# A change to a kernel

A Trainium2 kernel in raw Bass. Each change is traced through the code before it is run; then its result is given, and at the end why.

## The inputs

From the reference program:

~~~python
kernel_name = 'mk_adaln_ffn_d2_seqx_r4_6e709a'
~~~

The reference program's inputs, by name, type and shape:

~~~text
x: float32 [4, 512, 512]
fside_BxSxS_0: float32 [4, 512, 512]
cond_512: float32 [4, 128]
L0_cond_w: float32 [512]
L0_cond_u: float32 [512]
L0_ffn_router_w: float32 [512, 8]
L0_ffn_gate_w: float32 [8, 512, 512]
L0_ffn_up_w: float32 [8, 512, 512]
L0_ffn_down_w: float32 [8, 512, 512]
L0_ffn_shared_gate_w: float32 [512, 512]
L0_ffn_shared_up_w: float32 [512, 512]
L0_ffn_shared_down_w: float32 [512, 512]
L1_cond_w: float32 [512]
L1_cond_u: float32 [512]
L1_ffn_w1: float32 [2048, 512]
L1_ffn_w2: float32 [512, 2048]
~~~

## The kernel

This version passes the check below. Parts that the changes do not touch are left out, as marked.

~~~python
from contextlib import ExitStack
import concourse.bass as bass
from concourse import mybir
F32 = mybir.dt.float32
BF16 = mybir.dt.bfloat16
I32 = mybir.dt.int32
U32 = mybir.dt.uint32
ALU = mybir.AluOpType
ACT = mybir.ActivationFunctionType
AX = mybir.AxisListType
P = 128
EXP30 = 10686474581524.463
MAGIC = 12582912.0
EPS = 1e-5
class Steps:
    def __init__(self, eng, sem):
        self.eng, self.sem, self.base, self.n = eng, sem, 0, 0
    def mark(self, ins):
        self.n += 1
        ins.then_inc(self.sem, 1)
    def settle(self):
        self.eng.wait_ge(self.sem, self.base + self.n)
    def enter(self, i, per, first=0):
        self.start, self.per = self.base + self.n, per
        self.base, self.n = i * per + (self.start - first * per), 0
    def leave(self, count):
        assert self.n == self.per, (self.n, self.per)
        self.base, self.n = self.start + count * self.per, 0
def build(nc, x, fside, cond, w0, u0, router_w, gate_w, up_w, down_w, sh_gate, sh_up, sh_down,
          w1c, u1c, w1, w2, out, slot_rows, slot_out):
    B, T, C = x.shape
    TD = cond.shape[1]
    E = router_w.shape[1]
    F = gate_w.shape[2]
    FF = w1.shape[0]
    KC = C // P
    KF = F // P
    KG = FF // P
    TQ = T // P
    NT = B * TQ
    NCH = B * KC
    NS = NT + E - 1
    STEPS_A = 25
    NU = 2 * NT
    WE = 3 * KC * F
# ... lines 46 to 53 left out
    def ytok_tiles(z):
        b, c = (z - 5) // 4, (z - 5) % 4
        if b == B - 1:
            return range(4 * b, 4 * b + 4) if c == 0 else ()
        return [4 * b + q for q in ((), (0,), (1, 2), (3,))[c]]
    def units_in_a(z):
        return range(2 * (z - 21), 2 * (z - 21) + 2) if z >= 21 else ()
    def units_at(s):
        return range(8 + 4 * (s - NT), 12 + 4 * (s - NT)) if NT <= s < NT + 6 else ()
    with ExitStack() as ctx:
        def sb(name, shape, dt=F32):
            return ctx.enter_context(nc.sbuf_tensor(name, shape, dt))
        def sem(name):
            return ctx.enter_context(nc.semaphore(name))
        resid = sb("resid", [P, NT * C])
        ytok = sb("ytok", [P, NT * C])
        r1tok = ytok
# ... lines 71 to 123 left out
        lgT = work[0:E, 7, :]
        lg = sb("lg", [P, NT, E])
        score = sb("score", [P, NT])
        rt = num[:, :, :].rearrange("p a (k t) -> p (a k) t", t=NT * E)
        rs = den[:, 0, 0:240].rearrange("p (k s) -> p k s", k=10)
        tabf = den[0:1, 1, 384:480].rearrange("p (a s) -> p a s", a=3)
        cmp3 = den[0:1, 1, 0:384].rearrange("p (a s e) -> p a s e", a=2, e=8)
        tabi = sb("tabi", [1, 3, 32], I32)
        pos = sb("pos", [P, NT], U32)
        wstat = sb("wstat", [P, 2, 16])
        wsum = sb("wsum", [P, 2])
        magic = sb("magic", [P, 1])
        posn = sb("posn", [P, 2], U32)
        wq = sb("wq", [P, 2, 8])
        sc = sb("sc", [P, 2, 16])
        bank = [ctx.enter_context(nc.psum_tensor(f"bank{i}", [P, 512], F32)) for i in range(8)]
        KPS, XPS, GPS, UPS, DPS, YPS, LPS, MPS = bank
        s_const = sem("s_const")
        s_par = sem("s_par")
        s_tf = sem("s_tf")
        s_f = [sem("s_f0"), sem("s_f1")]
        s_x = [sem("s_xin0"), sem("s_xin1")]
        s_ws = [sem("s_ws0"), sem("s_ws1")]
        s_wsh = sem("s_wsh")
        s_resid = sem("s_resid")
        s_zero = sem("s_zero")
        s_ktr = sem("s_ktr")
        s_xtr = sem("s_xtr")
        s_kexp = sem("s_kexp")
        s_kcopy = sem("s_kcopy")
        s_tx = sem("s_tx")
# ... lines 155 to 188 left out
        s_xetr = sem("s_xetr")
        s_xeT = sem("s_xeT")
        s_eg = sem("s_eg")
        s_eu = sem("s_eu")
        s_et = sem("s_et")
        s_eh = sem("s_eh")
        s_ehtr = sem("s_ehtr")
        s_ehT = sem("s_ehT")
        s_eo = sem("s_eo")
        s_oe = sem("s_oe")
        s_ost = [sem("s_ost0"), sem("s_ost1")]
        s_wr = [sem("s_wr0"), sem("s_wr1")]
        s_tern = sem("s_tern")
        s_wtr = sem("s_wtr")
        s_wT = sem("s_wT")
        s_alone = sem("s_alone")
        s_mo = [sem(f"s_mo{j}") for j in range(4)]
        s_x1 = sem("s_x1")
        s_t1 = sem("s_t1")
        s_q1 = sem("s_q1")
        s_q1tr = sem("s_q1tr")
        s_q1T = sem("s_q1T")
        s_hh = sem("s_hh")
        s_gelu = sem("s_gelu")
        s_sc1 = sem("s_sc1")
        s_y1 = sem("s_y1")
        s_amax = sem("s_amax")
        s_rnd = sem("s_rnd")
        s_q2 = sem("s_q2")
        s_q2tr = sem("s_q2tr")
        s_q2Ta = sem("s_q2Ta")
        s_q2Tv = sem("s_q2Tv")
        s_out = sem("s_out")
        s_fin = sem("s_fin")
        s_store = [sem("s_store0"), sem("s_store1")]
        s_vstep = sem("s_vstep")
        s_gstep = sem("s_gstep")
        s_astep = sem("s_astep")
        N_CONST = 13
        def late(a, n):
            return wexp[:, a * 512:(a + n) * 512]
        gel = late(0, 8).rearrange("p (a f) -> p a f", a=2)
        t1 = late(8, 2).rearrange("p (a c) -> p a c", a=2)
        y1 = late(10, 1)
        q1 = late(11, 1).bitcast(BF16).rearrange("p (a c) -> p a c", a=2)
        q1T = late(12, 1).bitcast(BF16).rearrange("p (a k t) -> p a k t", a=2, k=KC)
        q2 = late(13, 2).bitcast(BF16)
        q2T = late(15, 2).bitcast(BF16).rearrange("p (g t) -> p g t", g=KG)
        fin = late(17, 2).rearrange("p (a c) -> p a c", a=2)
        HPS = bank[0:4]
        QPS = bank[4][:, :].bitcast(BF16)
        TPS = [bank[5][:, :].bitcast(BF16), bank[6][:, :].bitcast(BF16)]
        OPS = bank[7]
        WPS = [KPS[:, :].bitcast(BF16), MPS[:, :].bitcast(BF16)]
        def route_1(dve, st, v_):
            def one(ins):
                st.mark(ins)
                st.settle()
            t_e = [P, NT, E]
            f = lambda k: rt[:, k, :].rearrange("p (t e) -> p t e", e=E)
            dve.wait_ge(s_lg, B)
            v_.tensor_reduce(score[:], lg[:, :, :], AX.X, ALU.max).then_inc(s_score, 1)
            dve.wait_ge(s_score, 1)
            st.mark(v_.tensor_tensor(out=f(0), in0=lg[:, :, :], in1=score[:].unsqueeze(2).to_broadcast(t_e),
                                     op=ALU.is_equal))
            st.settle()
# ... lines 255 to 261 left out
            def one(ins):
                st.mark(ins)
                st.settle()
# ... lines 265 to 301 left out
        def _(sp):
# ... lines 303 to 334 left out
            for e in range(E):
# ... lines 336 to 354 left out
                sp.wait_ge(s_wl, 48 * (e + 1))
            with sp.Fori(0, NT // 2) as i:
                for a in range(2):
                    sp.wait_ge(s_fin, i * 2 + (a + 2))
                    sp.dma_start(out_v[bass.ds(i * 2 + a, 1)].rearrange("o p c -> (o p) c"),
                                 fin[:, a]).then_inc(s_store[a], 16)
            for a in range(2):
                sp.wait_ge(s_store[a], 16 * (NT // 2 + 1))
        @block.gpsimd
        def _(pool):
            st = Steps(pool, s_gstep)
            g = nc.gpsimd
            g.memset(ident[:], 0.0).then_inc(s_const, 1)
# ... lines 368 to 370 left out
            g.memset(zero, 0.0).then_inc(s_const, 1)
            pool.wait_ge(s_const, 5)
            g.affine_select(out=ident[:], in_=ident[:], compare_op=ALU.not_equal, fill=1.0, base=0,
                            pattern=[[-1, P]], channel_multiplier=1).then_inc(s_const, 1)
            g.affine_select(out=upper, in_=ones[:], compare_op=ALU.is_gt, fill=0.0, base=0,
                            pattern=[[1, P]], channel_multiplier=-1).then_inc(s_const, 1)
            g.iota(iota_e[:], pattern=[[1, E]], base=-E, channel_multiplier=0,
                   allow_small_or_imprecise_dtypes=True).then_inc(s_const, 1)
            g.iota(iota_j[:], pattern=[[P, NT]], base=0, channel_multiplier=0,
                   allow_small_or_imprecise_dtypes=True).then_inc(s_const, 1)
            g.iota(iota_s[:], pattern=[[1, 24]], base=0, channel_multiplier=0,
                   allow_small_or_imprecise_dtypes=True).then_inc(s_const, 1)
            g.iota(sign_e[:], pattern=[[0, E // 2], [-2, 2]], base=1, channel_multiplier=0,
                   allow_small_or_imprecise_dtypes=True).then_inc(s_const, 1)
            g.memset(magic[:], MAGIC).then_inc(s_const, 1)
            pool.wait_ge(s_const, 6)
            g.tensor_copy(identb[:], ident[:]).then_inc(s_const, 1)
            def alone():
                pool.sem_inc(s_alone, 1)
            def products(n, p):
                pool.wait_ge(s_kexp, n + 1)
                g.tensor_tensor(out=ekv[:, p], in0=kk[:, p, 0], in1=ksb[:, p], op=ALU.mult).then_inc(s_pre, 1)
                pool.wait_ge(s_pre, n + 1)
                st.mark(g.tensor_tensor(out=ksb[:, p], in0=kk[:, p, 1], in1=ksb[:, p], op=ALU.mult))
            def sums(n, p):
                pool.wait_ge(s_comb, n + 1)
                st.settle()
                st.mark(g.tensor_tensor(out=den[:, p], in0=den[:, p], in1=kk[:, p, 1], op=ALU.add))
                st.settle()
                g.tensor_tensor(out=num[:, p], in0=num[:, p], in1=ksb[:, p], op=ALU.add).then_inc(s_nd, 1)
            for z in range(STEPS_A):
                if z < NCH:
                    products(z, z % 2)
                if 1 <= z <= NCH:
                    sums(z - 1, (z - 1) % 2)
                if z == 18:
                    pool.wait_ge(s_zero, 16 * (NS + 1))
                    pool.wait_ge(s_pos, 1)
                    for t in range(NT):
                        pool.wait_ge(s_scaled, t + 1)
                        g.indirect_dma_start(slot_rows[:, :],
                                             bass.IndirectOffsetOnAxis(ap=pos[:, t:t + 1], axis=0),
                                             ytok[:, t * C:(t + 1) * C], None).then_inc(s_scat, 16)
                if z >= 9:
                    m = z - 9
                    pool.wait_ge(s_dn, m + 1)
                    pool.wait_ge(s_resid, 16 * B)
                    g.tensor_tensor(out=resid[:, m * C:(m + 1) * C], in0=resid[:, m * C:(m + 1) * C],
                                    in1=dn_sb, op=ALU.add).then_inc(s_res, 1)
            for s in range(4):
                if s >= 1:
                    sums(NCH + s - 1, (s - 1) % 2)
                products(NCH + s, s % 2)
            with pool.Fori(1, 4) as i:
                st.enter(i, 4 * 2, 1)
                for c in range(KC):
                    sums(i * KC + (NCH + c - 1), (c + 1) % 2)
                    products(i * KC + (NCH + c), c % 2)
                st.leave(3)
            sums(2 * NCH - 1, 1)
            for a in range(2):
                pool.wait_ge(s_ost[a], 16 * ((NS + 1 - a) // 2 + 1))
            for t in range(NT + 3):
                if t < NT:
                    g.indirect_dma_start(resid[:, t * C:(t + 1) * C], None, slot_out[:, :],
                                         bass.IndirectOffsetOnAxis(ap=pos[:, t:t + 1], axis=0),
                                         compute_op=ALU.add).then_inc(s_mo[t % 4], 16)
                if t >= 3:
                    pool.wait_ge(s_mo[(t - 3) % 4], 16 * ((t - 3) // 4 + 1))
                    pool.sem_inc(s_x1, 1)
            with pool.Fori(0, NT // 2) as i:
                st.enter(i, 2)
                for a in range(2):
                    t = i * 2 + a
                    r = r1tok[:, bass.ds(t * C, C)]
                    pool.wait_ge(s_t1, t + 1)
                    st.mark(g.tensor_tensor(out=t1[:, a], in0=t1[:, a], in1=r, op=ALU.mult))
                    st.settle()
                    g.tensor_tensor(out=r, in0=r, in1=t1[:, a], op=ALU.add).then_inc(s_y1, 1)
                st.leave(NT // 2)
        @block.scalar
        def _(act):
            st = Steps(act, s_astep)
            a_ = nc.scalar.activation
            act.wait_ge(s_par, 96)
            act.wait_ge(s_tf, 1)
            a_(tf[:], dhalf[:], ACT.Sigmoid).then_inc(s_tf, 1)
            for l in range(2):
                st.mark(a_(ew[:, l], par[:, 2 * l], ACT.Exp))
            st.settle()
            a_(ew[:, :, :], ew[:, :, :], ACT.Exp, scale=-1.0).then_inc(s_tf, 1)
            def k_in(n, p):
                act.wait_ge(s_ktr, n + 1)
                if not isinstance(n, int) or n >= 2:
                    act.wait_ge(s_nd, n - 1)
                a_(ksb[:, p], KPS[:, :], ACT.Copy).then_inc(s_kcopy, 1)
                act.wait_ge(s_ukc, n + 1)
                a_(kk[:, p], kk[:, p], ACT.Exp).then_inc(s_kexp, 1)
            def r_out(n, b, c):
                act.wait_ge(s_rtr, n - (NCH - 1))
                act.wait_ge(s_scat, 16 * NT)
                a_(r1tok[:, bass.ds(b * (TQ * C), TQ * C)].rearrange("p (q c) -> p q c", q=TQ)
                   [:, :, c * P:(c + 1) * P], YPS[:, :].rearrange("p (q c) -> p q c", q=TQ),
                   ACT.Copy).then_inc(s_rev, 1)
            def x_tanh(n):
                act.wait_ge(s_xtr, n + 1)
                if n >= 2:
                    act.wait_ge(s_y, n - 1)
                a_(tx[:, n % 2], XPS[:, :], ACT.Tanh, scale=0.5).then_inc(s_tx, 1)
            for z in range(STEPS_A):
                if z < NCH:
# ... lines 482 to 484 left out
                    for j in range(2):
                        act.wait_ge(s_ws[j], 16 * (n + 1))
                        if n or j:
                            act.wait_ge(s_stat, 2 * n + j)
                        a_(junk, wstat_in[:, j], ACT.Square,
# ... lines 490 to 518 left out
                if z == 19:
                    act.wait_ge(s_sq, 1)
                    a_(wq[:, :, 1:2], wq[:, :, 0:1], ACT.Sqrt).then_inc(s_sq, 1)
            def xe_load(s, p):
                act.wait_ge(s_xetr, s + 1)
                act.dma_start(xe[:, p], rows_v[bass.ds(s, 1)].rearrange("o p c -> (o p) c")
                              ).then_inc(s_xe[p], 16)
            def xe_copy(s, p):
                act.wait_ge(s_xetr, s + 3)
                act.wait_ge(s_eu, s + 1)
                a_(xeT[:, p].rearrange("p k t -> p (k t)"), XPS[:, :], ACT.Copy).then_inc(s_xeT, 1)
            def e_tanh(s):
                act.wait_ge(s_eg, s + 1)
                act.wait_ge(s_eh, s + 1)
                a_(gtanh, GPS[:, :], ACT.Tanh, scale=0.5).then_inc(s_et, 1)
            def he_copy(s):
                act.wait_ge(s_ehtr, s + 2)
                act.wait_ge(s_eo, s + 1)
                a_(heT.rearrange("p k t -> p (k t)"), LPS[:, :], ACT.Copy).then_inc(s_ehT, 1)
            def o_copy(s, p, k):
                act.wait_ge(s_eo, s + 2)
                act.wait_ge(s_ost[p], k * 16 + 16)
                a_(oE[:, p], DPS[:, :], ACT.Copy).then_inc(s_oe, 1)
                act.wait_ge(s_oe, s + 2)
                act.dma_start(moe_v[bass.ds(s, 1)].rearrange("o p c -> (o p) c"), oE[:, p]
                              ).then_inc(s_ost[p], 16)
# ... lines 545 to 553 left out
            e_tanh(0)
            def e_step(s, p, k, chunk=None, ratio=None, fetch=True, last=False, units=()):
                if chunk:
                    n, b, c = chunk
# ... lines 558 to 565 left out
                for u in units[0:2]:
                    unit_load(u)
                if not last:
                    e_tanh(s + 1)
                if chunk:
# ... lines 571 to 577 left out
            def unit_load(u):
                act.wait_ge(s_tern, u - 1)
                src = w1_v[u] if u < NT else w2_v[(u - NT) // 4, :, (u - NT) % 4 * 512:((u - NT) % 4 + 1) * 512]
                act.dma_start(wraw_e[:, u % 2], src).then_inc(s_wr[u % 2], 16)
            for s in range(4):
                e_step(s, s % 2, s // 2, (NCH + s, 0, s), (NCH, 0, 0) if s == 3 else None)
            with act.Fori(1, 4) as i:
                for c in range(KC):
                    e_step(i * KC + c, c % 2, i * 2 + c // 2, (i * KC + (NCH + c), i, c),
                           (i * KC + (NCH + c - 3), i + (c + 1) // KC - 1, (c + 1) % KC))
            act.wait_ge(s_ktr, 2 * NCH)
            for s in range(NT, NS):
                n = NCH + s - 3
                e_step(s, s % 2, s // 2, None, (n, B - 1, n % KC) if n < 2 * NCH else None,
                       s + 2 < NS, s == NS - 1, units_at(s))
            def tanh_1(t, a):
                act.wait_ge(s_x1, t + 1)
                if not isinstance(t, int) or t >= 2:
                    act.wait_ge(s_y1, t - 1)
                a_(t1[:, a], resid[:, bass.ds(t * C, C)], ACT.Tanh, scale=0.5).then_inc(s_t1, 1)
            def q1T_copy(t, a):
                act.wait_ge(s_q1tr, t + 2)
                act.wait_ge(s_hh, t * 4 + 4)
                a_(q1T[:, a].rearrange("p k t -> p (k t)"), QPS[:, 0:512], ACT.Copy).then_inc(s_q1T, 1)
            def gelu(t, a, j):
                act.wait_ge(s_q2, t * 2 + 1)
                act.wait_ge(s_hh, t * 4 + (j + 9))
                a_(gel[:, a, j * 512:(j + 1) * 512], HPS[j][:, :], ACT.Gelu,
                   scale=sc[:, a, 4:5]).then_inc(s_gelu, 1)
            def scale_2(t, a):
                act.wait_ge(s_amax, t + 1)
                for h in range(2):
                    a_(gel[:, a, h * 1024:(h + 1) * 1024], gel[:, a, h * 1024:(h + 1) * 1024], ACT.Identity,
                       scale=sc[:, a, 6:7], bias=magic[:, 0:1]).then_inc(s_rnd, 1)
            def q2T_half(t):
                act.wait_ge(s_q2tr, t + 2)
                act.wait_ge(s_out, t + 1)
                a_(q2T[:, 0:8].rearrange("p g t -> p (g t)"), TPS[0], ACT.Copy).then_inc(s_q2Ta, 1)
            tanh_1(0, 0)
            tanh_1(1, 1)
            q1T_copy(0, 0)
            for j in range(4):
                gelu(0, 0, j)
            scale_2(0, 0)
            def step_1(t, a, more, most):
                if more:
                    q1T_copy(t + 1, 1 - a)
                    gelu(t + 1, 1 - a, 0)
                    gelu(t + 1, 1 - a, 1)
                q2T_half(t)
                if more:
                    gelu(t + 1, 1 - a, 2)
                    gelu(t + 1, 1 - a, 3)
                if most:
                    tanh_1(t + 2, a)
                if more:
                    scale_2(t + 1, 1 - a)
            with act.Fori(0, 7) as i:
                for a in range(2):
                    step_1(i * 2 + a, a, True, True)
            step_1(14, 0, True, False)
            step_1(15, 1, False, False)
        @block.tensor
        def _(pe):
            pe.sem_inc(s_xetr, 2)
            pe.sem_inc(s_eu, 2)
            pe.sem_inc(s_eh, 1)
            pe.sem_inc(s_ehtr, 1)
            pe.sem_inc(s_eo, 1)
            pe.wait_ge(s_const, N_CONST)
            mm, tr = nc.tensor.matmul, nc.tensor.transpose
            def four(out, src, idt, done):
                for q in range(4):
                    last = tr(out[:, q * P:(q + 1) * P], src(q), idt)
                last.then_inc(done, 1)
            def k_tr(n, p, count):
                pe.wait_ge(s_f[p], count)
                if not isinstance(n, int) or n >= 1:
                    pe.wait_ge(s_kcopy, n)
                four(KPS, lambda q: fk[:, p, q, :], ident[:], s_ktr)
            def r_tr(n, p):
                pe.wait_ge(s_y, n + 1)
                if not isinstance(n, int):
                    pe.wait_ge(s_rev, n - NCH)
                elif n > NCH:
                    pe.wait_ge(s_rev, n - NCH)
                four(YPS, lambda q: num[:, p, q * P:(q + 1) * P], ident[:], s_rtr)
            def w_tr(u):
                pe.wait_ge(s_tern, u + 1)
                if u >= 2:
                    pe.wait_ge(s_wT, u - 1)
                four(WPS[u % 2], lambda q: wtern[:, u % 2, q * P:(q + 1) * P], identb[:], s_wtr)
            for z in range(STEPS_A):
                if z < NCH:
# ... lines 672 to 674 left out
                    if n:
                        pe.wait_ge(s_tx, n)
                    four(XPS, lambda q: xk[:, n % 2, q, :], ident[:], s_xtr)
                if z >= 9:
                    m = z - 9
# ... lines 680 to 716 left out
                if z == 17:
                    pe.wait_ge(s_oh, 1)
                    mm(MPS[:, 128:256], upper, rt[:, 5, :], start=True, stop=True)
                    mm(MPS[:, 256:384], ones[:], rt[:, 5, :], start=True, stop=True).then_inc(s_cum, 1)
                if z == 18:
                    pe.wait_ge(s_wsum, 1)
                    mm(MPS[:, 384:386], ones[:], wsum[:], start=True, stop=True).then_inc(s_wtot, 1)
                for u in units_in_a(z):
                    w_tr(u)
            def e_in(s, p, k):
                pe.wait_ge(s_xe[p], k * 16 + 16)
                if not isinstance(s, int) or s >= 1:
                    pe.wait_ge(s_xeT, s)
                four(XPS, lambda q: xe[:, p, q * P:(q + 1) * P], ident[:], s_xetr)
            def e_gate_up(s, p):
                loads = pe.value_load(tabi[0:1, 0, bass.ds(s, 1)], min_val=48, max_val=48 * E)
                at = pe.value_load(tabi[0:1, 1, bass.ds(s, 1)], min_val=0, max_val=WE)
                pe.wait_ge(s_wl, loads)
                pe.wait_ge(s_xeT, s + 1)
                pe.wait_ge(s_eh, s + 1)
                for m_, ps, done in ((0, GPS, s_eg), (1, UPS, s_eu)):
                    for k in range(KC):
                        last = mm(ps[:, :], xeT[:, p, k, :], wexp[:, bass.ds(at + (m_ * KC + k) * F, F)],
                                  start=k == 0, stop=k == KC - 1)
                    last.then_inc(done, 1)
            def e_h(s, p):
                pe.wait_ge(s_eh, s + 2)
                pe.wait_ge(s_ehT, s + 1)
                four(LPS, lambda q: hE[p][:, q * P:(q + 1) * P], ident[:], s_ehtr)
            def e_down(s):
                at = pe.value_load(tabi[0:1, 1, bass.ds(s, 1)], min_val=0, max_val=WE)
                pe.wait_ge(s_ehT, s + 2)
                pe.wait_ge(s_oe, s + 1)
                for j in range(KF):
                    last = mm(DPS[:, :], heT[:, j, :], wexp[:, bass.ds(at + (2 * KC + j) * F, F)],
                              start=j == 0, stop=j == KF - 1)
                last.then_inc(s_eo, 1)
# ... lines 754 to 757 left out
            pe.wait_ge(s_wT, 8)
            def e_step(s, p, k, chunk=None, ratio=None, fetch=True, last=False, units=()):
                if ratio is not None:
                    r_tr(*ratio)
                if not last:
                    e_gate_up(s + 1, 1 - p)
                if chunk:
# ... lines 765 to 773 left out
            for s in range(4):
                e_step(s, s % 2, s // 2, (NCH + s, s % 2, 16 * ((NCH + s) // 2 + 1)),
                       (NCH, 0) if s == 3 else None)
            with pe.Fori(1, 4) as i:
                for c in range(KC):
                    e_step(i * KC + c, c % 2, i * 2 + c // 2,
                           (i * KC + (NCH + c), c % 2, i * 32 + 16 * ((NCH + c) // 2 + 1)),
                           (i * KC + (NCH + c - 3), (c + 1) % 2))
            for s in range(NT, NS):
                n = NCH + s - 3
                e_step(s, s % 2, s // 2, None, (n, n % 2) if n < 2 * NCH else None,
                       s + 2 < NS, s == NS - 1, units_at(s))
            def q1_tr(t, a):
                pe.wait_ge(s_q1, t + 1)
                pe.wait_ge(s_q1T, t + 1)
                four(QPS, lambda q: q1[:, a, q * P:(q + 1) * P], identb[:], s_q1tr)
                pe.wait_ge(s_q1T, t + 2)
            def hidden(t, a, j):
                pe.wait_ge(s_gelu, t * 4 + (j + 1))
                for k in range(KC):
                    last = mm(HPS[j][:, :], q1T[:, a, k, :], w1T[:, k, j * 512:(j + 1) * 512],
                              start=k == 0, stop=k == KC - 1)
                last.then_inc(s_hh, 1)
            def q2_tr(t):
                pe.wait_ge(s_q2, t * 2 + 6)
                pe.wait_ge(s_q2Ta, t + 1)
                pe.wait_ge(s_q2Tv, t + 1)
                for g in range(KG):
                    last = tr(TPS[g // 8][:, g % 8 * P:(g % 8 + 1) * P], q2[:, g * P:(g + 1) * P], identb[:])
                last.then_inc(s_q2tr, 1)
            def result(t):
                pe.wait_ge(s_q2Ta, t + 2)
                pe.wait_ge(s_q2Tv, t + 2)
                pe.wait_ge(s_fin, t + 1)
                for g in range(KG):
                    last = mm(OPS[:, :], q2T[:, g, :], w2T[:, g, :], start=g == 0, stop=g == KG - 1)
                last.then_inc(s_out, 1)
            pe.wait_ge(s_wT, NU)
            q1_tr(0, 0)
            for j in range(4):
                hidden(0, 0, j)
            def step_1(t, a, more):
                if more:
                    q1_tr(t + 1, 1 - a)
                    hidden(t + 1, 1 - a, 0)
                    hidden(t + 1, 1 - a, 1)
                q2_tr(t)
                if more:
                    hidden(t + 1, 1 - a, 2)
                    hidden(t + 1, 1 - a, 3)
                result(t)
            with pe.Fori(0, 7) as i:
                for a in range(2):
                    step_1(i * 2 + a, a, True)
            step_1(14, 0, True)
            step_1(15, 1, False)
        @block.vector
        def _(dve):
            st = Steps(dve, s_vstep)
            v_ = nc.vector
            for s_, k in ((s_q1tr, 1), (s_q1T, 1), (s_hh, 8), (s_gelu, 4), (s_q2, 4),
                          (s_q2tr, 1), (s_q2Ta, 1), (s_q2Tv, 1), (s_out, 1), (s_fin, 1),
                          (s_store[0], 16), (s_store[1], 16)):
                dve.sem_inc(s_, k)
            dve.wait_ge(s_par, 96)
            v_.tensor_reduce(dhalf[:], cnd, AX.X, ALU.add).then_inc(s_tf, 1)
            dve.wait_ge(s_tf, 3)
            st.mark(v_.tensor_scalar(dhalf[:], tf[:], 0.5, 0.5, ALU.mult, ALU.add))
            st.mark(v_.tensor_scalar(osh[:], tf[:], 0.1, 0.4, ALU.mult, ALU.add))
            st.settle()
            for l in range(2):
                for c in range(KC):
                    st.mark(v_.tensor_scalar(dec[:, l, c, :], dhalf[:], ew[:, l, c:c + 1], None, ALU.mult))
            st.settle()
            dve.wait_ge(s_const, N_CONST)
            def guards(n, p, l, c):
                dve.wait_ge(s_kcopy, n + 1)
                st.mark(v_.tensor_scalar(kk[:, p, 0], ksb[:, p], 30.0, None, ALU.min))
                v_.tensor_scalar(kk[:, p, 1], ksb[:, p], par[:, 2 * l + 1, c:c + 1], 30.0,
                                 ALU.add, ALU.min).then_inc(s_ukc, 1)
            def scans(n, p, l, c, b):
                dve.wait_ge(s_pre, n + 1)
                if not isinstance(n, int) or n >= 1:
                    dve.wait_ge(s_comb, n)
                if not isinstance(n, int) or n >= 2:
                    dve.wait_ge(s_y, n - 1)
                if not isinstance(n, int) or n >= NCH + 2:
                    dve.wait_ge(s_rtr, n - (NCH + 1))
                d1 = dec[:, l, c, bass.ds(b, 1)]
                d = d1.to_broadcast([P, T])
                for sums_, bwd, src in ((den, bwd_d, kk[:, p, 0]), (num, bwd_n, ekv[:, p])):
                    st.mark(v_.tensor_tensor_scan(sums_[:, p], d, src, 0.0, ALU.mult, ALU.add))
                    st.mark(v_.tensor_tensor_scan(bwd[:, 0:T][:, ::-1], d, src[:, ::-1], 0.0,
                                                  ALU.mult, ALU.add))
                st.settle()
                st.mark(v_.scalar_tensor_tensor(out=den[:, p], in0=bwd_d[:, 1:T + 1], scalar=d1,
                                                in1=den[:, p], op0=ALU.mult, op1=ALU.add))
                st.settle()
                v_.scalar_tensor_tensor(out=num[:, p], in0=bwd_n[:, 1:T + 1], scalar=d1,
                                        in1=num[:, p], op0=ALU.mult, op1=ALU.add).then_inc(s_comb, 1)
            def ratio(n, p, l, b):
                dve.wait_ge(s_nd, n + 1)
                st.mark(v_.tensor_scalar(den[:, p], den[:, p], 1e-8, None, ALU.max))
                st.settle()
                st.mark(v_.reciprocal(den[:, p], den[:, p]))
                st.settle()
                o = osh[:, bass.ds(b, 1)]
                ins = v_.scalar_tensor_tensor(out=num[:, p], in0=num[:, p], scalar=o, in1=den[:, p],
                                              op0=ALU.mult, op1=ALU.mult)
# ... lines 883 to 890 left out
                v_.scalar_tensor_tensor(out=y0T[:, b % 2, n % KC, :], in0=tx[:, p], scalar=1.0, in1=num[:, p],
                                        op0=ALU.add, op1=ALU.mult).then_inc(s_y, 1)
            def tern(u, raw):
                j, a = u // NT, u % 2
                dve.wait_ge(s_wr[a], 16 * (u // 2 + 1))
                if u:
                    dve.wait_ge(s_tern, u)
                st.mark(v_.tensor_scalar(above, raw[:, a], wq[:, j, 4:5], 0.5, ALU.mult, ALU.is_gt))
                st.mark(v_.tensor_scalar(below, raw[:, a], wq[:, j, 4:5], -0.5, ALU.mult, ALU.is_lt))
                st.settle()
                if u >= 2:
                    dve.wait_ge(s_wtr, u - 1)
                v_.tensor_tensor(out=wtern[:, a], in0=above, in1=below, op=ALU.subtract).then_inc(s_tern, 1)
            def w_out(u):
                dve.wait_ge(s_wtr, u + 1)
                src = WPS[u % 2][:, 0:512].rearrange("p (k t) -> p k t", k=4)
                if u < NT:
                    dst = w1T[:, :, u * P:(u + 1) * P]
                else:
                    r, v = (u - NT) // 4, (u - NT) % 4
                    dst = w2T[:, v * 4:(v + 1) * 4, r * P:(r + 1) * P]
                v_.tensor_copy(dst, src).then_inc(s_wT, 1)
            for z in range(STEPS_A):
# ... lines 914 to 939 left out
                if z == 17:
                    v_.tensor_reduce(wsum[:], wstat[:, :, :], AX.X, ALU.add).then_inc(s_wsum, 1)
                if z == 18:
                    dve.wait_ge(s_wtot, 1)
                    v_.tensor_scalar(wq[:, :, 0:1], MPS[:, 384:386].rearrange("p (j o) -> p j o", o=1),
                                     1.0 / (FF * C), EPS, ALU.mult, ALU.max).then_inc(s_sq, 1)
                if z == 20:
                    w = lambda k: wq[:, :, k:k + 1]
                    def one(ins):
                        st.mark(ins)
                        st.settle()
# ... lines 951 to 956 left out
                    one(v_.reciprocal(w(5), w(4)))
                    v_.tensor_scalar(w(6), w(5), 1.0 / 127.0, None, ALU.mult).then_inc(s_rms, 1)
                us = list(units_in_a(z))
                for u in us:
# ... lines 961 to 963 left out
            def e_silu(s, p):
                dve.wait_ge(s_et, s + 1)
                st.mark(v_.scalar_tensor_tensor(out=gt1, in0=gtanh, scalar=1.0, in1=GPS[:, :],
                                                op0=ALU.add, op1=ALU.mult))
                st.settle()
                dve.wait_ge(s_eu, s + 3)
                if not isinstance(s, int) or s >= 1:
                    dve.wait_ge(s_ehtr, s)
                v_.scalar_tensor_tensor(out=hE[p], in0=gt1, scalar=0.5, in1=UPS[:, :],
                                        op0=ALU.mult, op1=ALU.mult).then_inc(s_eh, 1)
            dve.wait_ge(s_zero, 16 * (NS + 1))
            e_silu(0, 0)
            def e_step(s, p, chunk=None, scan=None, done=None, last=False, units=()):
                if done:
                    ratio(*done)
                if scan:
                    scans(*scan)
                for u in units[0:2]:
                    tern(u, wraw_e)
                if not last:
                    e_silu(s + 1, 1 - p)
                for u in units[0:2]:
# ... lines 986 to 992 left out
            for s in range(4):
                n = NCH + s
                e_step(s, s % 2, (n, s % 2, 1, s), (n - 1, (s - 1) % 2, 1, s - 1, 0) if s >= 1 else None,
                       (n - 2, s % 2, 1, 0) if s >= 2 else None)
            with dve.Fori(1, 4) as i:
                st.enter(i, 4 * (2 + 5 + 1 + 1), 1)
                for c in range(KC):
                    n = i * KC + (NCH + c)
                    e_step(i * KC + c, c % 2, (n, c % 2, 1, c),
                           (i * KC + (NCH + c - 1), (c + 1) % 2, 1, (c + 3) % KC, i + (c + 3) // KC - 1),
                           (i * KC + (NCH + c - 2), c % 2, 1, i + (c + 2) // KC - 1))
                st.leave(3)
            for s in range(NT, NS):
                e_step(s, s % 2, None, (2 * NCH - 1, 1, 1, KC - 1, B - 1) if s == NT else None,
                       (NCH + s - 2, s % 2, 1, B - 1) if s <= NT + 1 else None, s == NS - 1, units_at(s))
            def small(ins):
                st.mark(ins)
                st.settle()
            S = lambda a, j: sc[:, a, j:j + 1]
            def round_1(t, a):
                y = r1tok[:, bass.ds(t * C, C)]
                dve.wait_ge(s_y1, t + 1)
                small(v_.tensor_reduce(S(a, 0), y, AX.X, ALU.max, apply_absolute_value=True))
                small(v_.tensor_scalar(S(a, 0), S(a, 0), EPS, 1.0 / 127.0, ALU.max, ALU.mult))
                small(v_.reciprocal(S(a, 1), S(a, 0)))
                dve.wait_ge(s_gelu, t * 4)
                st.mark(v_.tensor_scalar(S(a, 4), S(a, 0), wq[:, 0, 5:6], None, ALU.mult))
                small(v_.tensor_scalar(y1, y, S(a, 1), MAGIC, ALU.mult, ALU.add))
                if not isinstance(t, int) or t >= 2:
                    dve.wait_ge(s_q1tr, t)
                v_.tensor_scalar(q1[:, a], y1, MAGIC, 127.0, ALU.subtract, ALU.min).then_inc(s_q1, 1)
            def largest(t, a):
                for h in range(2):
                    dve.wait_ge(s_gelu, t * 4 + (2 * h + 6))
                    st.mark(v_.tensor_reduce(S(a, 8 + h), gel[:, a, h * 1024:(h + 1) * 1024], AX.X, ALU.max,
                                             apply_absolute_value=True))
                st.settle()
                small(v_.tensor_tensor(out=S(a, 5), in0=S(a, 8), in1=S(a, 9), op=ALU.max))
                small(v_.tensor_scalar(S(a, 5), S(a, 5), EPS, 1.0 / 127.0, ALU.max, ALU.mult))
                dve.wait_ge(s_fin, t) if not isinstance(t, int) or t >= 1 else None
                st.mark(v_.tensor_scalar(S(a, 12), S(a, 5), wq[:, 1, 5:6], None, ALU.mult))
                v_.reciprocal(S(a, 6), S(a, 5)).then_inc(s_amax, 1)
            def round_2(t, a):
                for h in range(2):
                    dve.wait_ge(s_rnd, t * 2 + (h + 1))
                    dve.wait_ge(s_q2tr, t + 1)
                    v_.tensor_scalar(q2[:, h * 1024:(h + 1) * 1024], gel[:, a, h * 1024:(h + 1) * 1024],
                                     MAGIC, 127.0, ALU.subtract, ALU.min).then_inc(s_q2, 1)
            def finish(t, a, k):
                dve.wait_ge(s_out, t + 2)
                dve.wait_ge(s_store[a], k * 16 + 16)
                v_.scalar_tensor_tensor(out=fin[:, a], in0=OPS[:, :], scalar=S(a, 12),
                                        in1=resid[:, bass.ds(t * C, C)], op0=ALU.mult, op1=ALU.add
                                        ).then_inc(s_fin, 1)
            def q2T_half(t):
                dve.wait_ge(s_q2tr, t + 2)
                dve.wait_ge(s_out, t + 1)
                v_.tensor_copy(q2T[:, 8:16].rearrange("p g t -> p (g t)"), TPS[1]).then_inc(s_q2Tv, 1)
            dve.wait_ge(s_eo, NS + 1)
            round_1(0, 0)
            round_1(1, 1)
            largest(0, 0)
            def step_1(t, a, k, more, most):
                round_2(t, a)
                q2T_half(t)
                if most:
                    round_1(t + 2, a)
                if more:
                    largest(t + 1, 1 - a)
                finish(t, a, k)
            with dve.Fori(0, 7) as i:
                st.enter(i, 2 * (5 + 5))
                for a in range(2):
                    step_1(i * 2 + a, a, i, True, True)
                st.leave(7)
            step_1(14, 0, 7, True, False)
            step_1(15, 1, 7, False, False)
_INS = ['x', 'fside_BxSxS_0', 'cond_512', 'L0_cond_w', 'L0_cond_u', 'L0_ffn_router_w', 'L0_ffn_gate_w',
        'L0_ffn_up_w', 'L0_ffn_down_w', 'L0_ffn_shared_gate_w', 'L0_ffn_shared_up_w', 'L0_ffn_shared_down_w',
        'L1_cond_w', 'L1_cond_u', 'L1_ffn_w1', 'L1_ffn_w2']
def kernel(**inputs):
    import numpy as _np
    import concourse.bacc as _bacc
    from concourse import mybir as _mybir
    from concourse.bass_utils import run_bass_kernel_spmd as _run
    nc = _bacc.Bacc("TRN2", target_bir_lowering=False, num_devices=1)
    arrays, args = {}, []
    for name in _INS:
        a = _np.ascontiguousarray(inputs[name])
        arrays[f"in_{name}_dram"] = a
        args.append(nc.dram_tensor(f"in_{name}_dram", a.shape, _mybir.dt.from_np(a.dtype), kind="ExternalInput").ap())
    f32 = _mybir.dt.float32
    args.append(nc.dram_tensor("out_0_dram", inputs["x"].shape, f32, kind="ExternalOutput").ap())
    tokens, channels = inputs["x"].shape[0] * inputs["x"].shape[1], inputs["x"].shape[2]
    slots = tokens + 128 * inputs["L0_ffn_router_w"].shape[1]
    args.append(nc.dram_tensor("slot_rows", (slots, channels), f32, kind="Internal").ap())
    args.append(nc.dram_tensor("slot_out", (slots - 128, channels), f32, kind="Internal").ap())
# ... lines 1090 to 1093 left out
~~~

## The check

Each version is built for the chip and then run in the instruction-level simulator with its race detector on. The run must end, and the outputs must be finite and agree with the reference within bounds. A version can fail by a data race, a semaphore race, a deadlock, NaN or inf, wrong values, a read of memory that it has not written, or a refusal by the build. The simulator fills memory that was never written with NaN and refuses most reads of bytes that still belong to an earlier tile. The race detector takes semaphore waits and drains, with what follows from them, as order. Queue order serves between TensorE's matmuls and transposes, except in the row-tile case below; on another engine it does not order a compute instruction's write after an earlier compute instruction's read, whatever the distance. It also counts as data races, when nothing orders them, two engines on one PSUM bank and 32-partition quadrant, reads included; two matmuls from different row tiles of one tiling mode into one bank and quadrant; and two Pool instructions in which different Q7 cores both read or both write the same 16 partitions, the cores being counted from each operand's start partition. A wait on an engine's compute instruction covers its earlier compute instructions. Most reads of SBUF or PSUM bytes last written under another tensor's name are refused, padding included.

## Change 1, to the kernel above

~~~diff
--- before.py
+++ after.py
@@ -136,6 +136,7 @@
         posn = sb("posn", [P, 2], U32)
         wq = sb("wq", [P, 2, 8])
         sc = sb("sc", [P, 2, 16])
+        rsc = sb("rsc", [P, NT])
         bank = [ctx.enter_context(nc.psum_tensor(f"bank{i}", [P, 512], F32)) for i in range(8)]
         KPS, XPS, GPS, UPS, DPS, YPS, LPS, MPS = bank
         s_const = sem("s_const")
@@ -201,7 +202,6 @@
         s_tern = sem("s_tern")
         s_wtr = sem("s_wtr")
         s_wT = sem("s_wT")
-        s_alone = sem("s_alone")
         s_mo = [sem(f"s_mo{j}") for j in range(4)]
         s_x1 = sem("s_x1")
         s_t1 = sem("s_t1")
@@ -385,8 +385,6 @@
             g.memset(magic[:], MAGIC).then_inc(s_const, 1)
             pool.wait_ge(s_const, 6)
             g.tensor_copy(identb[:], ident[:]).then_inc(s_const, 1)
-            def alone():
-                pool.sem_inc(s_alone, 1)
             def products(n, p):
                 pool.wait_ge(s_kexp, n + 1)
                 g.tensor_tensor(out=ekv[:, p], in0=kk[:, p, 0], in1=ksb[:, p], op=ALU.mult).then_inc(s_pre, 1)
@@ -430,24 +428,21 @@
             sums(2 * NCH - 1, 1)
             for a in range(2):
                 pool.wait_ge(s_ost[a], 16 * ((NS + 1 - a) // 2 + 1))
-            for t in range(NT + 3):
+            for t in range(NT + 4):
                 if t < NT:
                     g.indirect_dma_start(resid[:, t * C:(t + 1) * C], None, slot_out[:, :],
                                          bass.IndirectOffsetOnAxis(ap=pos[:, t:t + 1], axis=0),
                                          compute_op=ALU.add).then_inc(s_mo[t % 4], 16)
-                if t >= 3:
+                if 3 <= t < NT + 3:
                     pool.wait_ge(s_mo[(t - 3) % 4], 16 * ((t - 3) // 4 + 1))
                     pool.sem_inc(s_x1, 1)
-            with pool.Fori(0, NT // 2) as i:
-                st.enter(i, 2)
-                for a in range(2):
-                    t = i * 2 + a
-                    r = r1tok[:, bass.ds(t * C, C)]
-                    pool.wait_ge(s_t1, t + 1)
-                    st.mark(g.tensor_tensor(out=t1[:, a], in0=t1[:, a], in1=r, op=ALU.mult))
+                if t >= 4:
+                    m = t - 4
+                    r = r1tok[:, m * C:(m + 1) * C]
+                    pool.wait_ge(s_t1, m + 1)
+                    st.mark(g.tensor_tensor(out=t1[:, m % 2], in0=t1[:, m % 2], in1=r, op=ALU.mult))
                     st.settle()
-                    g.tensor_tensor(out=r, in0=r, in1=t1[:, a], op=ALU.add).then_inc(s_y1, 1)
-                st.leave(NT // 2)
+                    g.tensor_tensor(out=r, in0=r, in1=t1[:, m % 2], op=ALU.add).then_inc(s_y1, 1)
         @block.scalar
         def _(act):
             st = Steps(act, s_astep)
@@ -613,30 +608,31 @@
                 act.wait_ge(s_q2tr, t + 2)
                 act.wait_ge(s_out, t + 1)
                 a_(q2T[:, 0:8].rearrange("p g t -> p (g t)"), TPS[0], ACT.Copy).then_inc(s_q2Ta, 1)
+            def step_1(t, a):
+                at = lambda m: not isinstance(t, int) or 0 <= t + m < NT
+                if at(1):
+                    for j in range(4):
+                        gelu(t + 1, 1 - a, j)
+                if at(2):
+                    q1T_copy(t + 2, a)
+                if at(4):
+                    tanh_1(t + 4, a)
+                if at(1):
+                    scale_2(t + 1, 1 - a)
+                if at(0):
+                    q2T_half(t)
             tanh_1(0, 0)
             tanh_1(1, 1)
+            tanh_1(2, 0)
             q1T_copy(0, 0)
-            for j in range(4):
-                gelu(0, 0, j)
-            scale_2(0, 0)
-            def step_1(t, a, more, most):
-                if more:
-                    q1T_copy(t + 1, 1 - a)
-                    gelu(t + 1, 1 - a, 0)
-                    gelu(t + 1, 1 - a, 1)
-                q2T_half(t)
-                if more:
-                    gelu(t + 1, 1 - a, 2)
-                    gelu(t + 1, 1 - a, 3)
-                if most:
-                    tanh_1(t + 2, a)
-                if more:
-                    scale_2(t + 1, 1 - a)
-            with act.Fori(0, 7) as i:
+            q1T_copy(1, 1)
+            step_1(-1, 1)
+            step_1(0, 0)
+            with act.Fori(0, 5) as i:
                 for a in range(2):
-                    step_1(i * 2 + a, a, True, True)
-            step_1(14, 0, True, False)
-            step_1(15, 1, False, False)
+                    step_1(i * 2 + (a + 1), 1 - a)
+            for t in range(11, NT):
+                step_1(t, t % 2)
         @block.tensor
         def _(pe):
             pe.sem_inc(s_xetr, 2)
@@ -787,8 +783,8 @@
                 pe.wait_ge(s_q1, t + 1)
                 pe.wait_ge(s_q1T, t + 1)
                 four(QPS, lambda q: q1[:, a, q * P:(q + 1) * P], identb[:], s_q1tr)
+            def hidden(t, a, j):
                 pe.wait_ge(s_q1T, t + 2)
-            def hidden(t, a, j):
                 pe.wait_ge(s_gelu, t * 4 + (j + 1))
                 for k in range(KC):
                     last = mm(HPS[j][:, :], q1T[:, a, k, :], w1T[:, k, j * 512:(j + 1) * 512],
@@ -809,24 +805,26 @@
                     last = mm(OPS[:, :], q2T[:, g, :], w2T[:, g, :], start=g == 0, stop=g == KG - 1)
                 last.then_inc(s_out, 1)
             pe.wait_ge(s_wT, NU)
+            def step_1(t, a):
+                at = lambda m: not isinstance(t, int) or 0 <= t + m < NT
+                if at(1):
+                    for j in range(4):
+                        hidden(t + 1, 1 - a, j)
+                if at(2):
+                    q1_tr(t + 2, a)
+                if at(-1):
+                    result(t - 1)
+                if at(0):
+                    q2_tr(t)
             q1_tr(0, 0)
-            for j in range(4):
-                hidden(0, 0, j)
-            def step_1(t, a, more):
-                if more:
-                    q1_tr(t + 1, 1 - a)
-                    hidden(t + 1, 1 - a, 0)
-                    hidden(t + 1, 1 - a, 1)
-                q2_tr(t)
-                if more:
-                    hidden(t + 1, 1 - a, 2)
-                    hidden(t + 1, 1 - a, 3)
-                result(t)
-            with pe.Fori(0, 7) as i:
+            q1_tr(1, 1)
+            step_1(-1, 1)
+            step_1(0, 0)
+            with pe.Fori(0, 5) as i:
                 for a in range(2):
-                    step_1(i * 2 + a, a, True)
-            step_1(14, 0, True)
-            step_1(15, 1, False)
+                    step_1(i * 2 + (a + 1), 1 - a)
+            for t in range(11, NT + 1):
+                step_1(t, t % 2)
         @block.vector
         def _(dve):
             st = Steps(dve, s_vstep)
@@ -1029,8 +1027,7 @@
                 st.settle()
                 small(v_.tensor_tensor(out=S(a, 5), in0=S(a, 8), in1=S(a, 9), op=ALU.max))
                 small(v_.tensor_scalar(S(a, 5), S(a, 5), EPS, 1.0 / 127.0, ALU.max, ALU.mult))
-                dve.wait_ge(s_fin, t) if not isinstance(t, int) or t >= 1 else None
-                st.mark(v_.tensor_scalar(S(a, 12), S(a, 5), wq[:, 1, 5:6], None, ALU.mult))
+                st.mark(v_.tensor_scalar(rsc[:, bass.ds(t, 1)], S(a, 5), wq[:, 1, 5:6], None, ALU.mult))
                 v_.reciprocal(S(a, 6), S(a, 5)).then_inc(s_amax, 1)
             def round_2(t, a):
                 for h in range(2):
@@ -1041,7 +1038,7 @@
             def finish(t, a, k):
                 dve.wait_ge(s_out, t + 2)
                 dve.wait_ge(s_store[a], k * 16 + 16)
-                v_.scalar_tensor_tensor(out=fin[:, a], in0=OPS[:, :], scalar=S(a, 12),
+                v_.scalar_tensor_tensor(out=fin[:, a], in0=OPS[:, :], scalar=rsc[:, bass.ds(t, 1)],
                                         in1=resid[:, bass.ds(t * C, C)], op0=ALU.mult, op1=ALU.add
                                         ).then_inc(s_fin, 1)
             def q2T_half(t):
@@ -1049,24 +1046,29 @@
                 dve.wait_ge(s_out, t + 1)
                 v_.tensor_copy(q2T[:, 8:16].rearrange("p g t -> p (g t)"), TPS[1]).then_inc(s_q2Tv, 1)
             dve.wait_ge(s_eo, NS + 1)
+            def step_1(t, a, k=None):
+                at = lambda m: not isinstance(t, int) or 0 <= t + m < NT
+                if at(1):
+                    largest(t + 1, 1 - a)
+                if at(3):
+                    round_1(t + 3, 1 - a)
+                if at(-1):
+                    finish(t - 1, 1 - a, k)
+                if at(0):
+                    q2T_half(t)
+                if at(1):
+                    round_2(t + 1, 1 - a)
             round_1(0, 0)
             round_1(1, 1)
-            largest(0, 0)
-            def step_1(t, a, k, more, most):
-                round_2(t, a)
-                q2T_half(t)
-                if most:
-                    round_1(t + 2, a)
-                if more:
-                    largest(t + 1, 1 - a)
-                finish(t, a, k)
-            with dve.Fori(0, 7) as i:
+            step_1(-1, 1)
+            step_1(0, 0)
+            with dve.Fori(0, 5) as i:
                 st.enter(i, 2 * (5 + 5))
                 for a in range(2):
-                    step_1(i * 2 + a, a, i, True, True)
-                st.leave(7)
-            step_1(14, 0, 7, True, False)
-            step_1(15, 1, 7, False, False)
+                    step_1(i * 2 + (a + 1), 1 - a, i)
+                st.leave(5)
+            for t in range(11, NT + 1):
+                step_1(t, t % 2, (t - 1) // 2)
 _INS = ['x', 'fside_BxSxS_0', 'cond_512', 'L0_cond_w', 'L0_cond_u', 'L0_ffn_router_w', 'L0_ffn_gate_w',
         'L0_ffn_up_w', 'L0_ffn_down_w', 'L0_ffn_shared_gate_w', 'L0_ffn_shared_up_w', 'L0_ffn_shared_down_w',
         'L1_cond_w', 'L1_cond_u', 'L1_ffn_w1', 'L1_ffn_w2']
~~~

### Trace

1. The hunks in order.
- `rsc = sb("rsc", [P, NT])`: new SBUF tensor, 64 bytes per partition.
- `s_alone` and the Pool function `alone()` go.
- Pool tail: the gather loop runs to `NT + 4`. The `t1`/`r1tok` multiply and add move into it at `m = t - 4`. The Fori and its `enter`/`leave` go.
- ACT tail: new `step_1`, prologue and loop bounds; `tanh_1`, `q1T_copy`, `gelu`, `scale_2`, `q2T_half` reordered (bank 4 = `QPS`, `q1T`, `gel`, `t1`).
- PE: `pe.wait_ge(s_q1T, t + 2)` moves from the end of `q1_tr` to the head of `hidden`; new `step_1`, prologue and loop.
- DVE: `S(a, 12)` becomes `rsc[:, bass.ds(t, 1)]`, the `s_fin` wait in `largest` goes; new `step_1`, prologue and loop.

2. Small items. `rsc` column t is written in `largest(t)` and read in `finish(t)`, 128 partitions of fp32, the same kind of per-partition scalar operand as before. Each t has its own column, so the removed `wait_ge(s_fin, t)` has no buffer reuse left to guard. Does `finish` see the write? The mark precedes the reciprocal that raises `s_amax`; ACT `scale_2` waits on it, then `s_rnd`, `s_q2`, PE `q2_tr`, `result` and `s_out`, which `finish` awaits. The chain closes it. `alone()` has no printed caller; lines left out could name `s_alone`, and that is not guessed at.

3. Pool. At t=3: gather 3, wait for gather 0, `s_x1`=1. At t=4: gather 4, `s_x1`=2, then m=0 waits `s_t1 >= 1`. ACT's `tanh_1(0)` needs only `s_x1 >= 1`, so no cycle. At t=6, m=2 waits `s_t1 >= 3`; `tanh_1(2)` needs `s_x1 >= 3` (reached at t=5) and `s_y1 >= 1` (m=0). At t=18, m=14; the last trip of `range(20)` is t=19, m=15, so all 16 units are handled. The mark and settle pairs are static now, with `base + n` carried on after `leave(3)`. Pool's waits close.

4. DVE loop counts. `round_1` makes five marks (three `small`, one mark, one `small`) and `largest` five (two reductions, two `small`, one mark). A loop trip holds two of each: 20 = `2 * (5 + 5)`, so `leave(5)` passes its assertion. In the loop `finish(t - 1, 1 - a, k)` has t-1 = 2i+a and k=i; the tail's `(t - 1) // 2` gives k=5 at t=11 and k=7 at t=16. At t=-1 and t=0 `at(-1)` is false, so `k=None` is never used. `round_1` runs 0, 1 in the prologue, then 2 to 15 from t=-1 to 12: each once.

5. ACT counts by the same method. `tanh_1`: prologue 0, 1, 2, then t+4 from t=-1 gives 3 to 15: each once. `gelu` and `scale_2`: t+1 from t=-1 gives 0 to 15: each once. `q1T_copy`: prologue 0 and 1, then `if at(2): q1T_copy(t + 2, a)` at t=-1. `at(2)` evaluates 0 <= 1 < 16, true, so `q1T_copy(1, 1)` is issued again. That is 17 copies for 16 units.

6. PE likewise. Prologue `q1_tr(0, 0)`, `q1_tr(1, 1)`, then `step_1(-1, 1)`: `hidden(0, 0, j)` for four j, and `if at(2): q1_tr(t + 2, a)` = `q1_tr(1, 1)` again. Is this duplicate matched and harmless, since both engines run 17? That depends on the waits, which take unit numbers and not issue numbers.

7. Semaphore values by hand. The presets are `s_q1tr`=1, `s_q1T`=1, `s_hh`=8, `s_gelu`=4.
- PE `q1_tr(0)`: `s_q1 >= 1`, `s_q1T >= 1`; writes `QPS`; `s_q1tr`=2.
- ACT `q1T_copy(0)`: `s_q1tr >= 2`, `s_hh >= 4`; reads `QPS`; `s_q1T`=2.
- PE `q1_tr(1)`: `s_q1 >= 2`, `s_q1T >= 2`; writes `QPS`; `s_q1tr`=3.
- ACT `q1T_copy(1)`: `s_q1tr >= 3`, `s_hh >= 8` (preset); reads `QPS`; `s_q1T`=3.
- PE `hidden(0, 0, j)`: `s_q1T >= 2`, `s_gelu >= j+1`, at most 4 and met by the preset.
- PE second `q1_tr(1)`: `s_q1 >= 2`, `s_q1T >= 2`; writes `QPS`.

The second `q1_tr(1)` overwrites the bytes that ACT's first `q1T_copy(1)` reads. Does any wait place that copy before it? `s_q1T >= 2` is met by copy 0. The four `hidden` waits are also met by copy 0 and the presets. `s_q1 >= 2` comes from DVE's `round_1`, which does not wait on copy 1: `round_1(0)` and `round_1(1)` wait on `s_y1` and `s_gelu >= 0` and `>= 4`, the preset. Nothing orders ACT's read of bank 4 before PE's write.

8. The opposite order does not hold either: ACT's copy 1 needs only `s_q1tr >= 3`, from the first transpose. The pair is unordered both ways, on one bank and all quadrants. The Trainium skill's PSUM page states that a TensorE write against a ScalarE read of one bank and quadrant is a collision that the hardware does not arbitrate.

9. Does the old wait at the end of `q1_tr` matter? Formerly `pe.wait_ge(s_q1T, t + 2)` followed each transpose at once and would have held PE until copy 1. In `hidden(0)` it now asks only for 2. For a non-duplicated sequence `q1_tr(t)` waits `s_q1T >= t + 1`, meaning the copy of t-1 is done, which would suffice; it is the repeat that falls below the count.

10. After the repeat. `s_q1tr` reaches 4 through it, so ACT's `q1T_copy(2)`, waiting `s_q1tr >= 4`, is released by the duplicate of unit 1 and no longer waits for `q1_tr(2)`. `s_q1T` likewise runs one ahead, so `q1_tr(t)` and `hidden(t)` are released one copy too early for every later t. DVE's `round_1(3, 1)` waits `s_q1tr >= 3`, met by the first transpose of unit 1, while the repeat still reads `q1[:, 1]`: another unordered pair. The copies would pair with stale transposes, so wrong values are also possible. A hang from this is not indicated: extra increments only release waits sooner.

11. Does anything earlier stop the run? Up to step 7 the route needs `s_y1 >= 2`, which Pool reaches at t=5, m=1; ACT's `tanh_1(2)` closes as in step 3; `s_wT >= NU` is unchanged. Other banks (`HPS` 0 to 3, `TPS` 5 and 6, `OPS` 7) keep guards: `gelu(0)` waits `s_hh >= 9` to 12, `result` waits `s_fin >= t+1`.

12. Weighing. The unordered PE write and ACT read of `QPS` comes from two unconditionally issued calls, `q1_tr(1, 1)` twice, so it lies in the order relation whatever the timing. Wrong values from the shifted counts come later. The forecast is a data race on PSUM bank 4 at the start of the last phase.

Verdict before the run: it fails with a data race (chance of passing: 3 in 100).

### Result

The version failed with a data race.

~~~text
PsumBankConflict: PSUM bank conflict (core 0): Activation READ(bank4) and the earlier PE WRITE(bank4) both use PSUM bank 4, partitions 0-31, and nothing orders them: the earlier instruction is PE instruction #1162 and engine Activation is only synchronized with PE instructions through #1143.
Prior Instruction I-4930 :  PE Matmult out=[dt.bfloat16@bank4_set+256:[[1024, 128], [1, 128]]] in=[dt.bfloat16@identb_set:[[128, 128], [1, 128]], dt.bfloat16@wexp_set+12032:[[24576, 128], [1, 128]]] start_tensor_calc=True stop_tensor_calc=True is_transpose=True tile_size=(128, 128) tile_position=(0, 0) 
Current Instruction I-1776 : ACT Activation wait:S[s_hh]>=8 out=[dt.bfloat16@wexp_set+12800:[[24576, 128], [1, 512]]] in=[dt.bfloat16@bank4_set:[[1024, 128], [1, 512]], 0, 1, 0] func=ActivationFunctionType.Copy  update:S[s_q1T]++1
~~~

## Trying a fix

Steps 5 to 7 found it: PE #1162 is the repeated `q1_tr(1, 1)`, sixteen `hidden` matmuls past #1143, colliding with ACT's `q1T_copy(1, 1)`, `s_hh>=8`. Unit 1 must be issued once per engine; deleting both prologue calls keeps the order of `step_1`.

~~~diff
--- before.py
+++ after.py
@@ -626,5 +626,4 @@
             tanh_1(2, 0)
             q1T_copy(0, 0)
-            q1T_copy(1, 1)
             step_1(-1, 1)
             step_1(0, 0)
@@ -818,5 +817,4 @@
                     q2_tr(t)
             q1_tr(0, 0)
-            q1_tr(1, 1)
             step_1(-1, 1)
             step_1(0, 0)
~~~

Sixteen transposes and sixteen copies remain, so `s_q1tr` and `s_q1T` again match unit numbers: `q1_tr(t)` waits for copy t-1, and copy t for its own transpose. The new order puts `q1_tr(1)` behind `hidden(0)`, which needs only copy 0 and the presets, so no cycle appears. The `gel`, `q2`, `rsc` and bank guards still close when recounted. A later race in the reordered phase that the first fault hid is the remaining risk, and it looks small. Chance of passing: 90 in 100.

The patched version passed the check.

The run confirms that the repeat was the fault and that no second one hid behind it; the patched version was not run on a chip. The patch cures it, giving up only unit 1's transpose ahead of `hidden(0)` and its copy ahead of `gelu(0)`. Skipping unit 1 in `step_1(-1, 1)` instead would likely also serve; no run tested that, nor either deletion alone. "sixteen `hidden` matmuls past #1143" leaves out three transposes: #1162 is nineteen past.

## Why change 1 failed

The deciding rule stands in the message and on the Trainium skill's PSUM page: two engines may use one PSUM bank and quadrant only if something orders them. Before change 1, each unit was transposed once and PE waited for `t + 2` right after.

A run on a chip can be harmed: by that page, such accesses, where they meet in time, raise an error and spoil reads. Whether these two would meet is not shown.

The trace in hindsight. The forecast was right, by the real cause; step 7 decided it, after steps 5 and 6 found the repeated calls.

Step 10 is false in "another unordered pair". On DVE, `largest(1)` precedes `round_1(3)` and waits `s_gelu >= 10`. That count needs `gelu(1, 1, 1)`, which waits `s_hh >= 14`, a `hidden(1)` matmul that PE issues after the repeated transpose. So that write to `q1[:, 1]` is ordered.

Step 10's other point holds: `q1T_copy(2)`'s `s_q1tr >= 4` is met by the repeat, so stale values were possible (not run). The patched version lacks the repeat. Its pass also settles in the simulator what step 2 left open on `s_alone`, and bears out steps 3 and 4 on Pool and the DVE counts.

To carry over. When a software pipeline is re-skewed, list the unit numbers that the prologue and the first guarded steps issue on each engine: a repeated unit raises its semaphores once too often and asks a wait that an older unit already met.
